# A change to a kernel

A Trainium2 kernel in raw Bass for eight cores. Each change is traced through the code before it is run; then its result is given, and at the end why.

## The inputs

From the reference program:

~~~python
kernel_name = 'mk_adaln_d1_jaxref_1024_45a2c3'
~~~

The reference program's inputs, by name, type and shape, before any split over the cores:

~~~text
L0_attn_X: float32 [8, 2048, 1024]
L0_attn_Wq: float32 [1024, 1024]
L0_attn_Wk: float32 [1024, 1024]
L0_attn_Wv: float32 [1024, 1024]
L0_attn_W_G: float32 [1024, 1024]
L0_attn_W_O: float32 [1024, 1024]
L0_ffn_W1: float32 [1024, 4096]
L0_ffn_b1: float32 [4096]
L0_ffn_quantum_phases: float32 [4096]
L0_ffn_quantum_weights_real: float32 [4096]
L0_ffn_quantum_weights_imag: float32 [4096]
L0_ffn_W2: float32 [4096, 1024]
L0_ffn_b2: float32 [1024]
L0_c: float32 [8, 1024]
L0_wmod: float32 [1024, 6144]
~~~

## The kernel

This version passes the check below. Parts that the changes do not touch are left out, as marked.

~~~python
import numpy as np
import ml_dtypes
from contextlib import ExitStack
import concourse.bass as bass
import concourse.mybir as mybir
from concourse.bass_utils import run_bass_kernel_spmd
F32 = mybir.dt.float32
BF16 = mybir.dt.bfloat16
AF = mybir.ActivationFunctionType
ALU = mybir.AluOpType
AX = mybir.AxisListType
S, D, H, DH = 2048, 1024, 8, 128
# ... lines 13 to 19 left out
GAMMA_C = [float(g ** 128) for g in GAMMAS]
# ... lines 21 to 32 left out
STREAM = [("ca", dk) for dk in range(8)] + [("sa", dk) for dk in range(8)]
# ... lines 34 to 37 left out
ITEM = {key: i for i, key in enumerate(STREAM)}
MODSEG = {"sa": 0, "ca": 1, "ga": 2, "sb": 3, "cb": 4, "gb": 5}
COLUMN = {key: i for i, key in enumerate([(nm, k) for nm in ("ga", "sb", "cb", "gb") for k in range(8)])}
def stream_table():
    slot, nth, behind = [], [], {}
    count, last = [0] * 8, [None] * 8
# ... lines 44 to 50 left out
        last[s] = i
    return slot, nth, behind
def row_slot_table():
    place = {}
    for k in range(8):
        place[("ga", k)] = k
        place[("wo", k)] = k if k < 4 else k + 4
    for nm in ("sb", "cb"):
        for k in range(8):
            place[(nm, k)] = (0, 1, 8, 9)[k % 4]
    for k in range(8):
        place[("gb", k)] = (2, 3, 0, 1)[k % 4]
    table, count = {}, [0] * 12
    for key, slot in place.items():
# ... lines 65 to 70 stand in the diff
    return (first if j < 8 else second), (j % 8) // 4, j % 4
HT_STEP = [[], [], [], [], [], [], [0, 1, 2], [3, 4, 5, 6, 7]]
MOD_STEP = [[], [], [0], [1], [2, 3], [4], [5, 6], [7]]
def bank_table():
    order = [("hT", 0, dk) for dk in range(8)] + [("vg", 0, j) for j in range(16)]
    first = len(order)
    for t in range(NT):
        for j in range(16 if t > 0 else 0):
            order.append(("vg", t, j))
        for s in range(8):
            n = 8 * t + s
            order.append(("q", n))
# ... lines 83 to 87 left out
    for fk in range(32):
# ... lines 89 to 100 left out
    table, count = {}, [0] * 8
# ... lines 102 to 106 left out
def build_program():
# ... lines 108 to 113 left out
    Wo_h = nc.dram_tensor("L0_attn_W_O", [D, D], F32, kind="ExternalInput").ap()
# ... lines 115 to 117 left out
    b2_h = nc.dram_tensor("L0_ffn_b2", [1, D], F32, kind="ExternalInput").ap()
    c_h = nc.dram_tensor("c_row", [1, D], F32, kind="ExternalInput").ap()
    wmT_h = nc.dram_tensor("wmod_T", [6 * D, D], F32, kind="ExternalInput").ap()
# ... lines 121 to 124 left out
    x2_h = nc.dram_tensor("x2_scratch", [S, D], F32).ap()
    out_h = nc.dram_tensor("OUT", [S, D], F32, kind="ExternalOutput").ap()
    BASE = 16512
    def at(name, off, shape, dtype=F32):
        return nc.alloc_sbuf_tensor_at(name, shape, dtype, offset=BASE + off)
# ... lines 130 to 134 left out
    wo = at("wo", 65536, [128, 8, 1024], BF16)
    v_sb = at("v_sb", 81920, [128, 4, 1024], BF16)
    g_sb = at("g_sb", 90112, [128, 4, 1024], BF16)
    gT = [at(f"gT{i}", 98304 + 8192 * i, [128, 8, 512], BF16) for i in range(2)]
# ... lines 139 to 143 left out
    A = 131072
# ... lines 145 to 154 left out
    gated = [at(f"gated{i}", A + 27648 + 1024 * i, [128, 4, 128], BF16) for i in range(3)]
# ... lines 156 to 159 left out
    hpre = at("hpre", 172032, [128, 4, 1024], BF16)
    slots = [at("slot0", 180224, [128, 1024]), at("slot1", 184320, [128, 1024]),
             at("slot2", 122880, [128, 1024]), at("slot3", 126976, [128, 1024])]
    slots += [at(f"slot{4 + i}", A + 8192 + 4096 * i, [128, 1024]) for i in range(4)]
# ... lines 164 to 166 left out
    rows += [at(f"row{8 + i}", 172032 + 4096 * i, [128, 1024]) for i in range(2)]
    rows += [at(f"row{10 + i}", 163840 + 4096 * i, [128, 1024]) for i in range(2)]
# ... lines 169 to 175 stand in the diff
    ga = at("ga", 198656, [128, 1024])
    u_b = [at(f"u{i}", 202752 + 1024 * i, [128, 512], BF16) for i in range(2)]
    t_b = [at(f"t{i}", 204800 + 2048 * i, [128, 512]) for i in range(2)]
    C = 208896
    id_bf = at("id_bf_sb", C, [128, 128], BF16)
    ones = at("ones_sb", C + 256, [128, 128])
    vecs = at("vecs_sb", C + 768, [128, 128])
    cols = at("cols_sb", C + 2592, [128, 17])
    sa_c = at("sa_c", C + 1376, [128, 8])
    ca_c = at("ca_c", C + 1408, [128, 8])
    sb_c = at("sb_c", C + 1440, [128, 8])
    cb_c = at("cb_c", C + 1472, [128, 8])
# ... lines 188 to 191 left out
    keep = at("keep_sb", C + 2688, [128, 128])
    mvA = at("mvA", C + 1984, [128, 4, 2])
    stdA = at("stdA", C + 2016, [128, 4])
    rstdA = at("rstdA", C + 2048, [128, 4])
    st6w = at("st6w", C + 2080, [128, 2, 6])
    mv2 = at("mv2", C + 2144, [128, 16, 2])
    std2 = at("std2", C + 2272, [128, 16])
    rstd2 = at("rstd2", C + 2336, [128, 16])
    ss = at("ss", C + 2400, [128, 2, 4])
    gstd = at("gstd", C + 2432, [128, 2, 4])
    grs = at("grs", C + 2464, [128, 2, 4])
# ... lines 203 to 215 stand in the diff
            return ctx.enter_context(nc.semaphore(name))
        psum = [ctx.enter_context(nc.psum_tensor(f"pb{i}", [128, 512], F32)) for i in range(8)]
# ... lines 218 to 222 left out
        s_b2 = sem("s_b2_loaded")
# ... lines 224 to 226 left out
        s_x0 = [sem(f"s_x0_{c}_loaded") for c in range(4)]
# ... lines 228 to 231 left out
        s_ld = [sem(f"s_slot{i}_loaded") for i in range(8)]
        s_cons = sem("s_stream_item_used")
# ... lines 234 to 236 left out
        s_wvf = [sem(f"s_wvf{k}_loaded") for k in range(8)]
# ... lines 238 to 241 left out
        s_lr = [sem(f"s_row{i}_loaded") for i in range(12)]
# ... lines 243 to 248 left out
        s_v = sem("s_dve_chain")
# ... lines 250 to 258 left out
        s_wg = [sem(f"s_wg{k}_loaded") for k in range(8)]
        s_wqk = [sem(f"s_wqk_head{h}_loaded") for h in range(8)]
        s_w1 = [sem(f"s_w1q{q}_loaded") for q in range(4)]
        s_w2 = [sem(f"s_w2q{q}_loaded") for q in range(4)]
# ... lines 263 to 267 left out
        s_m3 = sem("s_m123_ready")
        s_m4 = sem("s_m4_ready")
        s_mb = sem("s_mb_cast")
        s_mp = sem("s_mp_cast")
        s_av = sem("s_av_mm")
# ... lines 273 to 286 stand in the diff
            b, u = banks[key]
            eng.wait_ge(s_full[b], u + 1)
        def wait_copied(eng, key):
            b, u = banks[key]
            eng.wait_ge(s_free[b], u + 1)
        def bank(key):
            return psum[banks[key][0]]
        def sem_full(key):
            return s_full[banks[key][0]]
        def sem_copied(key):
            return s_free[banks[key][0]]
# ... lines 298 to 303 stand in the diff
                    dst = slots[slot_of[i]]
                    if kind in MODSEG:
                        src = wmT_h[MODSEG[kind] * 1024 + k * 128:MODSEG[kind] * 1024 + (k + 1) * 128, :]
                    elif kind == "x":
# ... lines 308 to 314 stand in the diff
                    sync.dma_start(dst[:, :], src).then_inc(s_ld[slot_of[i]], 16)
                def res_load(n):
# ... lines 317 to 327 stand in the diff
                    if n < 32:
                        wait_copied(sync, ("wo", e // 8, e % 8))
                        dst = x2_h[rows, cs]
# ... lines 331 to 339 stand in the diff
                        last = ("x", 4 * tt + c) if tt < 4 else ("x2", 4 * (tt - 4) + c)
                        sync.wait_ge(s_cons, ITEM[last] + 1)
# ... lines 342 to 347 stand in the diff
                    sync.dma_start_transpose(
                        gT[(n // 8) % 2][:, n % 8, :].rearrange("p (c d) -> p c d", c=4),
                        gated[n % 3][:, :, :].rearrange("p c d -> p (c d)")).then_inc(s_gtr[n % 3], 16)
# ... lines 351 to 368 left out
                for n in range(3):
                    res_load(n)
# ... lines 371 to 373 left out
                    issue(("x", 8 + c))
                for n in range(2, 8):
# ... lines 376 to 381 stand in the diff
                        gated_transposed(6 + g)
                    res_store(g)
# ... lines 384 to 409 left out
                for t in range(NT):
# ... lines 411 to 413 left out
                    for m in range(8):
                        if t < 3 and m == 0:
# ... lines 416 to 423 stand in the diff
                    for dst, src in ((wq, Wq_h), (wk, Wk_h)):
                        gpsimd.dma_start(dst[:, h, :, :], src[h * 128:(h + 1) * 128, :]
                                         ).then_inc(s_wqk[h], 16)
                def centre_right(k):
                    gpsimd.wait_ge(s_vm, k + 1)
                    gpsimd.tensor_tensor(wv[:, k, 512:1024].rearrange("p (h d) -> p h d", h=4),
                                         wvf[k][:, 512:1024].rearrange("p (h d) -> p h d", h=4),
                                         vmean[:, k, 4:8].unsqueeze(2).to_broadcast([128, 4, 128]),
                                         ALU.add).then_inc(s_wvp, 1)
                def row_load(nm, k):
                    slot, _ = row_of[(nm, k)]
                    if nm in MODSEG:
                        src = wmT_h[MODSEG[nm] * 1024 + k * 128:MODSEG[nm] * 1024 + (k + 1) * 128, :]
                    else:
                        src = Wo_h[k * 128:(k + 1) * 128, :]
                    gpsimd.dma_start(rows[slot][:, :], src).then_inc(s_lr[slot], 16)
# ... lines 440 to 477 left out
                for k in range(2):
                    gpsimd.wait_ge(s_wod, WO_ORDER.index(k) + 1)
# ... lines 480 to 494 left out
                wait_full(gpsimd, ("wo", 1, 7))
# ... lines 496 to 502 left out
                    row_load("gb", k)
# ... lines 504 to 510 stand in the diff
                    w1_block(2, h)
                for h in range(8):
                    wait_full(gpsimd, ("w1", 0, h) if h > 0 else ("k", 31))
                    w1_block(3, h)
                gpsimd.wait_ge(s_gated, 32)
# ... lines 516 to 521 stand in the diff
                    w2_block(1, f)
                wait_full(gpsimd, ("wo", 3, 7))
# ... lines 524 to 529 left out
            def _(tensor):
                pos = [0]
# ... lines 532 to 538 left out
                def transposes_h(tt, dk):
                    p = take(("hT", tt, dk))
                    if dk == 0:
                        tensor.wait_ge(s_cons, ITEM[("x", 4 * tt + 3)] + 1)
                    for c in range(4):
                        mm = tensor.matmul(p[:, c * 128:(c + 1) * 128], hpre[:, c, dk * 128:(dk + 1) * 128],
                                           id_bf[:, :], start=True, stop=True)
                    mm.then_inc(sem_full(("hT", tt, dk)), 1)
                def first_transposes():
                    p = [take(("hT", 0, dk)) for dk in range(8)]
                    for c in range(4):
                        tensor.wait_ge(s_x0n, c + 1)
                        for dk in range(8):
# ... lines 552 to 554 left out
                            if c == 3:
                                mm.then_inc(sem_full(("hT", 0, dk)), 1)
                def first_g():
# ... lines 558 to 572 left out
                    for j in range(8):
# ... lines 574 to 577 left out
                        mm.then_inc(sem_full(("vg", 0, j)), 1)
                def first_v():
                    p = {}
                    for dk in range(8):
# ... lines 582 to 587 left out
                        for j in range(8, 16):
# ... lines 589 to 594 left out
                            if dk == 7:
                                mm.then_inc(sem_full(("vg", 0, j)), 1)
# ... lines 597 to 604 left out
                def vg(t, j):
# ... lines 606 to 617 left out
                    mm.then_inc(sem_full(("vg", t, j)), 1)
                def proj(name, wt, n):
# ... lines 620 to 623 left out
                    for dk in range(8):
                        mm = tensor.matmul(p[:, :], wt[:, h, dk, :], hT_of(t)[:, dk, :],
                                           start=(dk == 0), stop=(dk == 7))
                    mm.then_inc(sem_full((name, n)), 1)
                def skt(n):
# ... lines 629 to 638 left out
                    for c in range(4):
                        mm = tensor.matmul(psum[3][:, c * 128:(c + 1) * 128], k[:, c, :], q[:, c, :],
                                           start=True, stop=True)
                    mm.then_inc(s_sc, 1)
                    if n > 0:
                        tensor.wait_ge(s_ktm, n)
                    for c in range(4):
# ... lines 646 to 653 stand in the diff
                            wait_copied(tensor, ("vg", 0, j))
                    if n > 0:
                        if n <= 24:
                            tensor.wait_ge(s_m4, n)
                        else:
                            tensor.wait_ge(s_m3, n)
                    for c in range(4 if n < 24 else 3):
                        mm = tensor.matmul(psum[5][:, c * 128:(c + 1) * 128], ktm[n % 2][:, c, :],
                                           v_sb[:, c, h * 128:(h + 1) * 128], start=True, stop=True)
                    mm.then_inc(s_kv, 1)
                def av(n):
# ... lines 665 to 670 left out
                    if n >= 2:
                        tensor.wait_ge(s_gated, n - 1)
                    for c in range(4):
                        out = p[:, c * 128:(c + 1) * 128]
                        cross = t > 0 or c > 0
                        mm = tensor.matmul(out, abuf[n % 2][:, c, :], v_sb[:, c, h * 128:(h + 1) * 128],
                                           start=True, stop=not cross)
                        if cross:
                            st = mp[:, h, :] if c == 0 else mb[:, c - 1, :]
                            mm = tensor.matmul(out, qring[n % 3][:, c, :], st, start=False, stop=True)
                    mm.then_inc(s_av, 1)
                def out_proj(t, g):
# ... lines 683 to 690 stand in the diff
                        mm = tensor.matmul(p[:, :], gT[t % 2][:, h, c * 128:(c + 1) * 128],
                                           wo[:, h, half * 512:(half + 1) * 512],
                                           start=(h == 0), stop=(h == 7))
                    mm.then_inc(sem_full(("wo", t, g)), 1)
                def tail(t, j):
# ... lines 696 to 706 stand in the diff
                        mm = tensor.matmul(p[:, :], act[:, fk, c * 128:(c + 1) * 128],
                                           w2[fk // 8][:, fk % 8, half * 512:(half + 1) * 512],
                                           start=(first and fk == fks[0]), stop=(last and fk == fks[-1]))
                    return mm
                tensor.wait_ge(s_crow, 16)
                tensor.wait_ge(s_ones, 1)
                for half in range(2):
                    tensor.matmul(psum[6 + half][:, :], ones[0:1, :], c_row[:, half * 512:(half + 1) * 512],
# ... lines 715 to 720 left out
                for t in range(NT):
# ... lines 722 to 726 left out
                    for s in range(8):
                        n = 8 * t + s
                        proj("q", wq, n)
                        if s >= 2 and t > 0:
# ... lines 731 to 736 stand in the diff
                        if s >= 1:
                            kv(n - 1)
# ... lines 739 to 742 left out
                for t in range(NT):
                    for fk in range(32):
# ... lines 745 to 752 left out
                        for dk in range(8):
                            if fk == 0:
                                tensor.wait_ge(s_h2, 8 * (t + 2) + dk + 1)
                            mm = tensor.matmul(p[:, :], w1[q][:, dk, f * 128:(f + 1) * 128], hT0[:, dk, :],
                                               start=(dk == 0), stop=(dk == 7))
                        mm.then_inc(sem_full(("w1", t, fk)), 1)
                        if t == 0 and 10 <= fk < 18:
                            out_proj(3, fk - 10)
                            if fk == 17:
# ... lines 762 to 767 stand in the diff
                        down = []
                        for q in (0, 1):
# ... lines 770 to 775 left out
                        for m in range(8):
                            for q in (2, 3):
# ... lines 778 to 780 left out
                                mm = w2_part(down[m], m, range(8 * q, 8 * q + 8), False, q == 3)
                            mm.then_inc(sem_full(("w2", 0, m)), 1)
                    else:
                        for m in range(8):
                            p = take(("w2", t, m))
                            for q in range(4):
                                if m == 0:
# ... lines 788 to 794 stand in the diff
                    key = ("hT", tt, dk)
                    wait_full(scalar, key)
                    scalar.activation(hT_of(tt)[:, dk, :], bank(key)[:, :], AF.Identity,
                                      bias=sa_c[:, dk:dk + 1], scale=ca_c[:, dk:dk + 1]
                                      ).then_inc(sem_copied(key), 1)
                def modulate(tt, dk):
# ... lines 801 to 806 left out
                    scalar.activation(hT_of(tt)[:, dk, :], hT_of(tt)[:, dk, :], AF.Identity,
                                      bias=bi[:, dk:dk + 1], scale=sc[:, dk:dk + 1]).then_inc(s_h2, 1)
# ... lines 809 to 813 left out
                def first_modulate(dk):
                    scalar.wait_ge(s_cons, ITEM[("sa", dk)] + 1)
                    scalar.wait_ge(s_hc, dk + 1)
                    scalar.activation(hT0[:, dk, :], hT0[:, dk, :], AF.Identity,
                                      bias=sa_c[:, dk:dk + 1], scale=ca_c[:, dk:dk + 1]).then_inc(s_h0, 1)
# ... lines 819 to 829 left out
                def vg_copy(t, j):
                    w, half, c = vg_kind(t, j)
                    key = ("vg", t, j)
                    if t > 0 and j == 8:
                        scalar.wait_ge(s_gated, 8 * t)
                    wait_full(scalar, key)
                    dst = v_sb if w == "v" else g_sb
                    scalar.activation(dst[:, c, half * 512:(half + 1) * 512], bank(key)[:, :],
                                      AF.Copy if w == "v" else AF.Silu).then_inc(sem_copied(key), 1)
                def k_copy(n):
                    key = ("k", n)
# ... lines 841 to 846 stand in the diff
                                      scale=cols[:, n % 8:n % 8 + 1]).then_inc(s_ktm, 1)
                def squares(n):
                    p = psum[6 + n % 2]
# ... lines 850 to 855 left out
                    scalar.activation(gstd[:, n % 2, :], ss[:, n % 2, :], AF.Sqrt,
                                      bias=cols[:, 9 + n % 8:10 + n % 8], scale=1.0 / 128.0
                                      ).then_inc(s_gstd, 1)
                def m4_cast(n):
                    h = n % 8
                    scalar.wait_ge(s_m4, n + 1)
                    scalar.activation(mp[:, h, :], mst[:, h, :], AF.Copy, scale=GAMMA_C[h]
                                      ).then_inc(s_mp, 1)
                def m_cast(n):
                    scalar.wait_ge(s_m3, n + 1)
                    scalar.activation(mb[:, :, :], chain[n % 2][:, :, :], AF.Copy,
                                      scale=GAMMA_C[n % 8]).then_inc(s_mb, 1)
                def ln_std(b):
                    scalar.wait_ge(s_lnv, b)
                    scalar.activation(stdA[:, :], mvA[:, :, 1], AF.Sqrt, bias=cols[:, 8:9]
                                      ).then_inc(s_lns, 1)
                def ln2_std(t):
                    scalar.wait_ge(s_l2v, 4 * (t + 1))
                    scalar.activation(std2[:, 4 * t:4 * t + 4], mv2[:, 4 * t:4 * t + 4, 1], AF.Sqrt,
                                      bias=cols[:, 8:9]).then_inc(s_l2s, 1)
                def tail_before(t, j):
# ... lines 877 to 882 stand in the diff
                        squares(n0 + 6)
                        if t < 3:
                            m4_cast(n0 + 6)
                    elif j == 3:
                        squares(n0 + 7)
                        if t < 3:
                            m4_cast(n0 + 7)
# ... lines 890 to 895 stand in the diff
                scalar.dma_start(vecs[:, :], vec_h).then_inc(s_vecs, 16)
                scalar.dma_start(keep[:, :], cst_h["keep"]).then_inc(s_keep, 16)
                for half in range(2):
                    scalar.wait_ge(s_crm, half + 1)
                    scalar.activation(silu_r[:, half * 512:(half + 1) * 512], psum[6 + half][:, :], AF.Silu
                                      ).then_inc(s_silu, 1)
                scalar.wait_ge(s_cols, 16)
                for c in range(4):
                    scalar.wait_ge(s_x0v, c + 1)
                    scalar.activation(stdA[:, c:c + 1], mvA[:, c, 1:2], AF.Sqrt, bias=cols[:, 8:9]
# ... lines 906 to 922 left out
                for t in range(NT):
# ... lines 924 to 935 left out
                    for s in range(8):
# ... lines 937 to 942 stand in the diff
                            squares(n - 2)
                            if t < 3:
                                m4_cast(n - 2)
                        if t > 0:
# ... lines 947 to 952 stand in the diff
                            for dk in HT_STEP[s]:
# ... lines 954 to 958 left out
                for t in range(NT):
                    for fk in range(32):
# ... lines 961 to 968 left out
                        scalar.activation(u_b[n % 2][:, :], bank(key)[:, :], AF.Sin,
                                          bias=be_c[:, fk:fk + 1], scale=0.1).then_inc(s_sin, 1)
# ... lines 971 to 978 left out
            def _(vector):
# ... lines 980 to 984 left out
                def loaded(key):
                    i = ITEM[key]
                    vector.wait_ge(s_ld[slot_of[i]], 16 * (nth_of[i] + 1))
# ... lines 988 to 1018 left out
                def ln_stats(srcs, part=range(4)):
                    for c in part:
                        x = srcs(c)
                        vector.bn_stats(st6[:, c, 0, :], x[:, 0:512])
                        op = vector.bn_stats(st6[:, c, 1, :], x[:, 512:1024])
                    if 3 not in part:
                        return
                    after(op)
                    for c in range(4):
                        op = vector.bn_aggr(mvA[:, c, :], st6[:, c, :, :])
                    op.then_inc(s_lnv, 1)
                def ln_normalise(b, srcs, used, part=range(4)):
                    if 0 in part:
                        vector.wait_ge(s_lns, b)
                        after(vector.reciprocal(rstdA[:, :], stdA[:, :]))
                        if b <= 2:
                            wait_full(vector, ("hT", b - 1, 7))
                    for c in part:
                        if b == 3:
                            vector.wait_ge(s_tr[c], 16)
                        vector.tensor_scalar(hpre[:, c, :], srcs(c)[:, :], mvA[:, c, 0:1], rstdA[:, c:c + 1],
                                             ALU.subtract, ALU.mult).then_inc(used, 1)
# ... lines 1041 to 1043 left out
                def ln2_normalise(t, c):
# ... lines 1045 to 1047 left out
                    vector.tensor_scalar(hpre[:, c, :], x[:, :], mv2[:, i, 0:1], rstd2[:, i:i + 1],
                                         ALU.subtract, ALU.mult).then_inc(s_cons, 1)
# ... lines 1050 to 1055 left out
                def first_normalise(c):
                    vector.wait_ge(s_x0s, c + 1)
                    after(vector.reciprocal(rstdA[:, c:c + 1], stdA[:, c:c + 1]))
                    vector.tensor_scalar(hpre[:, c, :], x0[c][:, :], mvA[:, c, 0:1], rstdA[:, c:c + 1],
                                         ALU.subtract, ALU.mult).then_inc(s_x0n, 1)
                def first_column(name, dk, dst):
                    x = loaded((name, dk))
                    vector.scalar_tensor_tensor(x[:, :], x[:, :], 1.0, silu_r[:, :], ALU.mult, ALU.mult,
                                                accum_out=dst[:, dk:dk + 1]).then_inc(s_cons, 1)
                    vector.wait_ge(s_cons, ITEM[(name, dk)] + 1)
# ... lines 1066 to 1077 left out
                def mod_column(nm, k, dst):
                    x = row_loaded(nm, k)
                    vector.scalar_tensor_tensor(x[:, :], x[:, :], 1.0, silu_r[:, :], ALU.mult, ALU.mult,
                                                accum_out=dst[:, k:k + 1]).then_inc(s_col, 1)
                def clamp_column(nm, col, dg):
# ... lines 1083 to 1087 left out
                    vector.tensor_mul(dg[:, :, :], id_bf[:, :].unsqueeze(1).to_broadcast([128, 8, 128]),
                                      col[:, :].unsqueeze(2).to_broadcast([128, 8, 128])).then_inc(s_diag, 1)
                def wo_scale(k):
                    x = row_loaded("wo", k)
                    vector.tensor_mul(wo[:, k, :], x[:, :], ga[:, :]).then_inc(s_wod, 1)
                def wv_means(k):
# ... lines 1094 to 1097 left out
                    vector.tensor_scalar(mean, mean, -1.0 / 128.0, None, ALU.mult).then_inc(s_vm, 1)
# ... lines 1099 to 1110 left out
                def second_modulate(dk):
                    key = ("hT", 1, dk)
                    wait_full(vector, key)
                    vector.tensor_scalar(hT1[:, dk, :], bank(key)[:, :], ca_c[:, dk:dk + 1], sa_c[:, dk:dk + 1],
                                         ALU.mult, ALU.add).then_inc(sem_copied(key), 1)
# ... lines 1116 to 1128 left out
                def states(n):
# ... lines 1130 to 1136 left out
                    for c in range(4 if t < 3 else 3):
                        dst = ch[:, c, :] if c < 3 else mst[:, h, :]
# ... lines 1139 to 1141 left out
                        else:
                            src = mst[:, h, :] if c == 0 else ch[:, c - 1, :]
                            op = vector.scalar_tensor_tensor(dst, src, GAMMA_C[h], kv, ALU.mult, ALU.add)
                        if c < 2:
                            after(op)
                        elif c == 2:
                            op.then_inc(s_m3, 1)
                            if t < 3:
                                vector.wait_ge(s_m3, n + 1)
                        else:
                            op.then_inc(s_m4, 1)
                def gate(n):
# ... lines 1154 to 1161 stand in the diff
                                                         grs[:, n % 2, c:c + 1],
                                                         g_sb[:, c, h * 128:(h + 1) * 128],
                                                         ALU.mult, ALU.mult)
# ... lines 1165 to 1173 stand in the diff
                    if g % 2 == 1:
                        after(op)
                        vector.bn_aggr(mv2[:, 4 * t + g // 2, :], st6w[:, :, :]).then_inc(s_l2v, 1)
                def tail(t, j):
                    n0 = 8 * t
                    if j == 0:
                        mask(n0 + 7)
                        if t >= 1:
                            ln2_reciprocal(t - 1)
                    elif j == 1:
                        states(n0 + 7)
# ... lines 1185 to 1187 left out
                def from_stream(t):
                    return lambda c: loaded(("x", 4 * t + c))
                def in_slots(t):
                    return lambda c: slots[slot_of[ITEM[("x", 4 * t + c)]]]
# ... lines 1192 to 1215 left out
                for t in range(NT):
                    for j in range(16 if t > 0 else 0):
# ... lines 1218 to 1232 left out
                        if t == 2:
                            if j == 6:
# ... lines 1235 to 1237 left out
                                ln_normalise(3, in_slots(3), s_cons)
                        if t == 3 and j == 6:
# ... lines 1240 to 1245 left out
                                ln2_normalise(0, c)
                            for k in range(6):
# ... lines 1248 to 1253 stand in the diff
                            states(n - 1)
                        if s >= 2:
# ... lines 1256 to 1269 stand in the diff
                            mod_column("cb", s // 2, cb_c)
                        if t == 3 and s in (1, 3):
                            mod_column("gb", 6 + s // 2, gb_c)
                for t in range(NT):
                    if t == 2:
                        ln2_reciprocal(3)
                    for fk in range(32):
# ... lines 1277 to 1279 left out
                        tb = t_b[n % 2]
# ... lines 1281 to 1283 left out
                        vector.scalar_tensor_tensor(tb[:, :], u_b[n % 2][:, :], ap_c[:, fk:fk + 1],
                                                    bank(key)[:, :], ALU.mult, ALU.add
                                                    ).then_inc(sem_copied(key), 1)
                        wait_copied(vector, key)
                        vector.tensor_scalar(act[:, fk, :], tb[:, :], b1_c[:, fk:fk + 1], 0.0,
                                             ALU.add, ALU.max).then_inc(s_act, 1)
                        if t == 0 and 10 <= fk < 18:
                            residual(3, fk - 10)
                        if t == 0 and fk == 4:
# ... lines 1293 to 1299 stand in the diff
                        if 1 <= t < 3 and fk in (20, 22, 24, 26):
                            ln2_normalise(t + 1, (fk - 20) // 2)
# ... lines 1302 to 1311 stand in the diff
                        wait_copied(vector, key)
                        vector.tensor_add(xr[:, :], xr[:, :], tb[:, :]).then_inc(s_outr, 1)
# ... lines 1314 to 1348 left out
~~~

## The check

Each version is built for the chip and then run in the instruction-level simulator with its race detector on. The run must end, and the outputs must be finite and agree with the reference within bounds. A version can fail by a data race, a semaphore race, a deadlock, NaN or inf, wrong values, a read of memory that it has not written, or a refusal by the build. The simulator fills memory that was never written with NaN and refuses most reads of bytes that still belong to an earlier tile.

## Change 1, to the kernel above

~~~diff
--- before.py
+++ after.py
@@ -65,6 +65,11 @@
         table[key] = (slot, count[slot])
         count[slot] += 1
     return table
+def xres_table():
+    place = [n % 5 if n < 32 else (n - 32) % 3 for n in range(64)]
+    return place, [place[:n].count(place[n]) for n in range(64)]
+GT_BY_PE = [n for n in range(32) if n // 8 in (0, 3)]
+GT_BY_DMA = [n for n in range(32) if n not in GT_BY_PE]
 WO_ORDER = (4, 5, 0, 1, 2, 3, 6, 7)
 def vg_kind(t, j):
     first, second = ("g", "v") if t == 0 else ("v", "g")
@@ -169,7 +174,7 @@
     wvf = [at(f"wvf{k}", 65536 + 4096 * k if k < 4 else 98304 + 4096 * (k - 4), [128, 1024])
            for k in range(8)]
     diag = [at("diag0", 77824, [128, 8, 128]), at("diag1", 194560, [128, 8, 128])]
-    xres = [at(f"xres{i}", 188416 + 2048 * i, [128, 512]) for i in range(3)]
+    xres = [at(f"xres{i}", 188416 + 2048 * i if i < 3 else 192512 + 2048 * i, [128, 512]) for i in range(5)]
     quant = at("quant", 188416, [128, 6, 96])
     gb = at("gb", 194560, [128, 1024])
     gbb2 = at("gbb2", 198656, [128, 1024])
@@ -203,13 +208,15 @@
     vmean = at("vmean", A + 31744, [128, 8, 8])
     gb_c = at("gb_c", C + 2496, [128, 8])
     sgn_c = at("sgn_c", C + 2528, [128, 8])
-    dummy = at("dummy", C + 2560, [128, 2])
+    dummy = at("dummy", C + 2560, [128, 8])
+    nmrA = dummy[:, 4:8]
     b1_c = vecs[:, 0:32]
     hbuf = [hT0, hT1]
     def hT_of(tt):
         return hbuf[tt % 2] if tt < 4 else hT0
     slot_of, nth_of, behind = stream_table()
     row_of = row_slot_table()
+    xr_of, xr_nth = xres_table()
     banks, order = bank_table()
     with ExitStack() as ctx:
         def sem(name):
@@ -273,14 +280,17 @@
         s_gsq = sem("s_gn_squares")
         s_gstd = sem("s_gn_std")
         s_gated = sem("s_gated_ready")
-        s_xl = [sem(f"s_xres{i}_loaded") for i in range(3)]
-        s_st = [sem(f"s_xres{i}_stored") for i in range(3)]
+        s_xl = [sem(f"s_xres{i}_loaded") for i in range(5)]
+        s_st = [sem(f"s_xres{i}_stored") for i in range(5)]
+        s_nmr = sem("s_ln_offset_ready")
         s_l2v = sem("s_ln2_var_ready")
         s_l2s = sem("s_ln2_std_ready")
         s_sin = sem("s_sin_ready")
         s_act = sem("s_act_ready")
         s_outr = sem("s_out_ready")
         s_tr = [sem(f"s_hpre{c}_transposed") for c in range(4)]
+        s_gtp = sem("s_gated_transposed_mm")
+        s_gtc = sem("s_gated_transposed_copied")
         s_gtr = [sem(f"s_gated{i}_transposed") for i in range(3)]
         s_h2 = sem("s_h_modulated_in_place")
         def wait_full(eng, key):
@@ -298,6 +308,8 @@
         with nc.Block("blk") as blk:
             @blk.sync
             def _(sync):
+                def stored(n):
+                    sync.wait_ge(s_st[xr_of[n]], 16 * (xr_nth[n] + 1))
                 def issue(key):
                     kind, k = key
                     i = ITEM[key]
@@ -308,7 +320,7 @@
                         src = X_h[k * 128:(k + 1) * 128, :]
                     else:
                         for e in (2 * k, 2 * k + 1):
-                            sync.wait_ge(s_st[e % 3], 16 * (e // 3 + 1))
+                            stored(e)
                         src = x2_h[k * 128:(k + 1) * 128, :]
                     if i in behind:
                         sync.wait_ge(s_cons, behind[i] + 1)
@@ -317,11 +329,11 @@
                     e = n % 32
                     rows, cs = slice((e // 2) * 128, (e // 2 + 1) * 128), slice((e % 2) * 512, (e % 2 + 1) * 512)
                     if n >= 32:
-                        sync.wait_ge(s_st[e % 3], 16 * (e // 3 + 1))
+                        stored(e)
                         src = x2_h[rows, cs]
                     else:
                         src = X_h[rows, cs]
-                    sync.dma_start(xres[n % 3][:, :], src).then_inc(s_xl[n % 3], 16)
+                    sync.dma_start(xres[xr_of[n]][:, :], src).then_inc(s_xl[xr_of[n]], 16)
                 def res_store(n):
                     e = n % 32
                     rows, cs = slice((e // 2) * 128, (e // 2 + 1) * 128), slice((e % 2) * 512, (e % 2 + 1) * 512)
@@ -331,9 +343,17 @@
                     else:
                         sync.wait_ge(s_outr, e + 1)
                         dst = out_h[rows, cs]
-                    sync.dma_start(dst, xres[n % 3][:, :]).then_inc(s_st[n % 3], 16)
-                    if 3 <= n + 2 < 64:
-                        sync.wait_ge(s_st[(n - 1) % 3], 16 * ((n - 1) // 3 + 1))
+                    sync.dma_start(dst, xres[xr_of[n]][:, :]).then_inc(s_st[xr_of[n]], 16)
+                    if 5 <= n + 3 < 32:
+                        stored(n - 2)
+                        res_load(n + 3)
+                    elif n == 31:
+                        for m in (30, 31, 27):
+                            stored(m)
+                        for m in range(32, 35):
+                            res_load(m)
+                    elif 35 <= n + 2 < 64:
+                        stored(n - 1)
                         res_load(n + 2)
                 def transposed(tt):
                     for c in range(4):
@@ -342,6 +362,8 @@
                         sync.dma_start_transpose(hT_of(tt)[:, :, c * 128:(c + 1) * 128], hpre[:, c, :]
                                                  ).then_inc(s_tr[c], 16)
                 def gated_transposed(n):
+                    if n not in GT_BY_DMA:
+                        return
                     sync.wait_ge(s_gated, n + 1)
                     if n % 8 == 0 and n >= 16:
                         wait_full(sync, ("wo", n // 8 - 2, 7))
@@ -376,6 +398,8 @@
                     gated_transposed(n)
                 wait_full(sync, ("k", 7))
                 sync.wait_ge(s_wod, 8)
+                for n in (3, 4):
+                    res_load(n)
                 transposed(2)
                 for g in range(8):
                     if g >= 2:
@@ -416,8 +440,8 @@
                             wait_full(sync, ("w1", t, 31))
                             transposed(5 + t)
                         res_store(32 + 8 * t + m)
-                for i in range(3):
-                    sync.wait_ge(s_st[i], 16 * len(range(i, 64, 3)))
+                for n in range(61, 64):
+                    stored(n)
             @blk.gpsimd
             def _(gpsimd):
                 def head_weights(h):
@@ -504,7 +528,6 @@
                 for dk in range(8):
                     wait_full(gpsimd, ("vg", 3, 7 + dk))
                     w1_block(0, dk)
-                gpsimd.dma_start(gbb2[:, :], b2_h.to_broadcast([128, D])).then_inc(s_b2, 16)
                 for h in range(8):
                     wait_full(gpsimd, ("q", 24 + h))
                     w1_block(1, h)
@@ -516,6 +539,9 @@
                 for f in range(8):
                     wait_full(gpsimd, ("w1", 0, f + 8))
                     w2_block(0, f)
+                for n in (28, 29):
+                    gpsimd.wait_ge(s_st[xr_of[n]], 16 * (xr_nth[n] + 1))
+                gpsimd.dma_start(gbb2[:, :], b2_h.to_broadcast([128, D])).then_inc(s_b2, 16)
                 gpsimd.wait_ge(s_cons, ITEM[("x2", 7)] + 1)
                 for f in range(8):
                     wait_full(gpsimd, ("w1", 0, f + 16))
@@ -646,8 +672,25 @@
                         mm = tensor.matmul(psum[4][:, c * 128:(c + 1) * 128], k[:, c, :], id_bf[:, :],
                                            start=True, stop=True)
                     mm.then_inc(s_ktp, 1)
+                moved = [0]
+                def gt(n):
+                    tensor.wait_ge(s_gated, n + 1)
+                    if moved[0] > 0:
+                        tensor.wait_ge(s_gtc, moved[0])
+                    moved[0] += 1
+                    last = min(n + 1, 8 * (n // 8) + 7)
+                    if n < 24:
+                        tensor.wait_ge(s_m4, last + 1)
+                    else:
+                        tensor.wait_ge(s_m3, last + 1)
+                    for c in range(4):
+                        mm = tensor.matmul(psum[5][:, c * 128:(c + 1) * 128], gated[n % 3][:, c, :], id_bf[:, :],
+                                           start=True, stop=True)
+                    mm.then_inc(s_gtp, 1)
                 def kv(n):
                     h = n % 8
+                    if moved[0] > 0:
+                        tensor.wait_ge(s_gtc, moved[0])
                     tensor.wait_ge(s_ktm, n + 1)
                     if n == 0:
                         for j in range(8, 16):
@@ -683,8 +726,12 @@
                     c, half = g // 2, g % 2
                     p = take(("wo", t, g))
                     if g == 0:
-                        for i in range(3):
-                            tensor.wait_ge(s_gtr[i], 16 * len(range(i, 8 * t + 8, 3)))
+                        if 8 * t in GT_BY_PE:
+                            tensor.wait_ge(s_gtc, GT_BY_PE.index(8 * t + 7) + 1)
+                        else:
+                            for i in range(3):
+                                tensor.wait_ge(s_gtr[i], 16 * len([n for n in GT_BY_DMA
+                                                                   if n % 3 == i and n < 8 * t + 8]))
                         if t == 0:
                             tensor.wait_ge(s_wod, 8)
                     for h in range(8):
@@ -696,11 +743,17 @@
                     n0 = 8 * t
                     if j == 0:
                         skt(n0 + 7)
+                        if n0 in GT_BY_PE:
+                            gt(n0 + 5)
                     elif j == 1:
                         av(n0 + 6)
                         kv(n0 + 7)
                     elif j == 3:
                         av(n0 + 7)
+                        if n0 in GT_BY_PE:
+                            gt(n0 + 6)
+                    elif j == 6 and n0 in GT_BY_PE:
+                        gt(n0 + 7)
                 def w2_part(p, m, fks, first, last):
                     c, half = m // 2, m % 2
                     for fk in fks:
@@ -731,6 +784,8 @@
                             av(n - 2)
                         if s >= 1:
                             skt(n - 1)
+                        if s >= 3 and n in GT_BY_PE:
+                            gt(n - 3)
                         proj("k", wk, n)
                         if s >= 2 and t == 0:
                             av(n - 2)
@@ -762,6 +817,7 @@
                                 tensor.wait_ge(s_mask, 32)
                                 tensor.wait_ge(s_ktm, 32)
                                 tensor.wait_ge(s_m3, 32)
+                                tensor.wait_ge(s_gtc, len(GT_BY_PE))
                                 tensor.wait_ge(s_gated, 32)
                                 tensor.wait_ge(s_rowc, 4)
                     if t == 0:
@@ -788,7 +844,7 @@
                                     tensor.wait_ge(s_act, 32 * t + 8 * q + 8)
                                 mm = w2_part(p, m, range(8 * q, 8 * q + 8), q == 0, q == 3)
                             mm.then_inc(sem_full(("w2", t, m)), 1)
-                assert pos[0] == len(order)
+                assert pos[0] == len(order) and moved[0] == len(GT_BY_PE)
             @blk.scalar
             def _(scalar):
                 def hT_copy(tt, dk):
@@ -841,6 +897,9 @@
                     wait_full(scalar, key)
                     scalar.activation(kring[n % 2][:, :, :], bank(key)[:, :], AF.Copy
                                       ).then_inc(sem_copied(key), 1)
+                def gt_copy(n):
+                    scalar.wait_ge(s_gtp, GT_BY_PE.index(n) + 1)
+                    scalar.activation(gT[(n // 8) % 2][:, n % 8, :], psum[5][:, :], AF.Copy).then_inc(s_gtc, 1)
                 def ktm_copy(n):
                     scalar.wait_ge(s_ktp, n + 1)
                     scalar.activation(ktm[n % 2][:, :, :], psum[4][:, :], AF.Copy,
@@ -877,6 +936,8 @@
                     n0 = 8 * t
                     if j == 0:
                         ktm_copy(n0 + 7)
+                        if n0 in GT_BY_PE:
+                            gt_copy(n0 + 5)
                         if t >= 1:
                             ln2_std(t - 1)
                     elif j == 1:
@@ -890,6 +951,8 @@
                 def tail_behind(t, j):
                     if j == 1:
                         m_cast(8 * t + 7)
+                    if j in (3, 6) and 8 * t in GT_BY_PE:
+                        gt_copy(8 * t + 5 + j // 3)
                 scalar.dma_start(c_row[:, :], c_h).then_inc(s_crow, 16)
                 scalar.dma_start(cols[:, :], cst_h["cols"]).then_inc(s_cols, 16)
                 scalar.dma_start(id_bf[:, :], cst_h["id_bf"]).then_inc(s_id, 16)
@@ -937,6 +1000,8 @@
                         n = 8 * t + s
                         if s >= 1:
                             ktm_copy(n - 1)
+                        if s >= 3 and n in GT_BY_PE:
+                            gt_copy(n - 3)
                         if t == 0:
                             k_copy(n)
                         if s >= 2:
@@ -947,6 +1012,13 @@
                             k_copy(n)
                         if t == 0 and s == 4:
                             ln_std(1)
+                        if t == 0 and s == 5:
+                            scalar.wait_ge(s_nmr, 1)
+                            scalar.wait_ge(s_cons, ITEM[("x", 5)] + 1)
+                            for c in (2, 3):
+                                scalar.activation(hpre[:, c, :], slots[slot_of[ITEM[("x", 4 + c)]]][:, :],
+                                                  AF.Identity, bias=nmrA[:, c:c + 1], scale=rstdA[:, c:c + 1]
+                                                  ).then_inc(s_cons, 1)
                         if s >= 1:
                             m_cast(n - 1)
                         if t == 0:
@@ -1154,8 +1226,11 @@
                     h = n % 8
                     vector.wait_ge(s_gstd, n + 1)
                     after(vector.reciprocal(grs[:, n % 2, :], gstd[:, n % 2, :]))
-                    if n >= 3:
-                        vector.wait_ge(s_gtr[n % 3], 16 * (n // 3))
+                    if n >= 3 and n - 3 in GT_BY_PE:
+                        vector.wait_ge(s_gtp, GT_BY_PE.index(n - 3) + 1)
+                    elif n >= 3:
+                        vector.wait_ge(s_gtr[n % 3], 16 * len([m for m in GT_BY_DMA
+                                                               if m % 3 == n % 3 and m < n]))
                     for c in range(4):
                         op = vector.scalar_tensor_tensor(gated[n % 3][:, c, :],
                                                          psum[6 + n % 2][:, c * 128:(c + 1) * 128],
@@ -1165,9 +1240,9 @@
                     op.then_inc(s_gated, 1)
                 def residual(t, g):
                     key, n = ("wo", t, g), 8 * t + g
-                    xr = xres[n % 3]
+                    xr = xres[xr_of[n]]
                     wait_full(vector, key)
-                    vector.wait_ge(s_xl[n % 3], 16 * (n // 3 + 1))
+                    vector.wait_ge(s_xl[xr_of[n]], 16 * (xr_nth[n] + 1))
                     vector.tensor_add(xr[:, :], bank(key)[:, :], xr[:, :]).then_inc(sem_copied(key), 1)
                     wait_copied(vector, key)
                     op = vector.bn_stats(st6w[:, g % 2, :], xr[:, :])
@@ -1248,6 +1323,12 @@
                                 mod_column("gb", k, gb_c)
                     for s in range(8):
                         n = 8 * t + s
+                        if t == 0 and 1 <= s <= 4:
+                            ln_stats(from_stream(1), [s - 1])
+                        if t == 0 and s == 5:
+                            ln_normalise(1, in_slots(1), s_cons, [0, 1])
+                            vector.scalar_tensor_tensor(nmrA, mvA[:, :, 0], -1.0, rstdA[:, :],
+                                                        ALU.mult, ALU.mult).then_inc(s_nmr, 1)
                         q_copy(n)
                         if s >= 1:
                             mask(n - 1)
@@ -1256,14 +1337,10 @@
                             gate(n - 2)
                         if t > 0:
                             residual(t - 1, s)
-                        if t == 0 and 1 <= s <= 3:
-                            ln_stats(from_stream(1), ([0], [1], [2, 3])[s - 1])
                         if t == 0:
                             for dk in HT_STEP[s]:
                                 if dk % 2 == 1:
                                     second_modulate(dk)
-                        if t == 0 and 4 <= s <= 5:
-                            ln_normalise(1, in_slots(1), s_cons, ([0, 1], [2, 3])[s - 4])
                         if t == 1 and s % 2 == 1:
                             mod_column("sb", s // 2, sb_c)
                         if t == 2 and s % 2 == 1:
@@ -1293,7 +1370,7 @@
                             clamp_column("gb", gb_c, diag[1])
                         if t == 0 and 5 <= fk < 9:
                             ln2_normalise(1, fk - 5)
-                        if t == 0 and fk == 20:
+                        if t == 0 and fk == 27:
                             vector.wait_ge(s_b2, 16)
                             vector.wait_ge(s_rowc, 4)
                             vector.tensor_mul(gbb2[:, :], gbb2[:, :], gb[:, :]).then_inc(s_gbb2, 1)
@@ -1302,10 +1379,10 @@
                     for m in range(8):
                         key, e = ("w2", t, m), 8 * t + m
                         n, cs = 32 + e, slice((m % 2) * 512, (m % 2 + 1) * 512)
-                        tb, xr = t_b[m % 2], xres[n % 3]
+                        tb, xr = t_b[m % 2], xres[xr_of[n]]
                         if e == 0:
                             vector.wait_ge(s_gbb2, 1)
-                        vector.wait_ge(s_xl[n % 3], 16 * (n // 3 + 1))
+                        vector.wait_ge(s_xl[xr_of[n]], 16 * (xr_nth[n] + 1))
                         after(vector.tensor_add(xr[:, :], xr[:, :], gbb2[:, cs]))
                         wait_full(vector, key)
                         vector.tensor_mul(tb[:, :], bank(key)[:, :], gb[:, cs]).then_inc(sem_copied(key), 1)
~~~

### Trace

**Step 1. The hunks in order.**
- `xres_table`, `GT_BY_PE` (0..7, 24..31), `GT_BY_DMA` (8..23): new tables.
- `xres` grows to five buffers; 3 and 4 sit at 198656 and 200704.
- `dummy` grows to [128, 8]; `nmrA` is its columns 4..7.
- New semaphores: `s_nmr`, `s_gtp`, `s_gtc`, two more each in `s_xl` and `s_st`.
- Sync: `stored`, new `res_store` prefetch, `gated_transposed` skips PE items, `res_load` 3 and 4 after `s_wod` 8, new final waits.
- GpSimd: the `gbb2` load moves behind stores 28 and 29.
- Tensor: `gt(n)` writes `psum[5]`; `kv`, `out_proj`, `tail` and the fk 17 waits change.
- Scalar: `gt_copy`, and normalisation of `hpre` c = 2, 3 in t = 0, s = 5.
- Vector: `gate` waits, `residual` indices, `ln_stats`/`ln_normalise` placement, `gbb2` multiply moved from fk 20 to fk 27.

**Step 2. Bytes.** `xres[3]` is 198656..200704 and `xres[4]` is 200704..202752, where `u0` begins. Both lie over `ga` and `gbb2`. `dummy` is C+2560..C+2592; `sgn_c` ends at C+2560 and `cols` begins at C+2592. Nothing overlaps there. Other uses of `dummy` are in left-out lines.

**Step 3. Can loads 3 and 4 overwrite `ga` while it is read?** The printed reader is `wo_scale`, with eight `s_wod` increments. Sync executes `sync.wait_ge(s_wod, 8)` immediately before loading 3 and 4. That closes the early end. At the late end, slots 3 and 4 have last users 28 and 29, since n ≥ 32 uses only slots 0..2. Slot 3 holds 3, 8, 13, 18, 23, 28, so the GpSimd wait is 96, its final value; slot 4 is the same. Only then does `gbb2` arrive.

**Step 4. Ring arithmetic.**
- n = 2: `stored(0)`, then load 5 into slot 0.
- n = 28: `stored(26)`, load 31; both are slot 1.
- n = 29 and 30: no branch matches.
- n = 31: waits 30 (slot 0), 31 (slot 1), 27 (slot 2), then loads 32, 33, 34 into 0, 1, 2.
- n = 32: nothing.
- n = 33: `stored(32)`, load 35 into slot 0.
- n = 61: `stored(60)`, load 63.

The final waits 61, 62, 63 cover slots 2, 0, 1. Each reload waits for the preceding store of that slot, so two DMAs in flight never share one slot's count. Reads of `x2_h` go through `stored(e)` for every e.

**Step 5. Does the later `gbb2` load close a cycle?** Vector waits `s_b2` at t = 0, fk 27. The load needs stores 28 and 29, whose residuals run at fk 14 and 15. The preceding GpSimd blocks wait up to `("w1", 0, 15)`. Vector has passed all of that by fk 27. Sync lines between the stores are partly left out, but x2 items 4..7 are consumed at fk 5..8, and items 12..15 need the last stores themselves. No printed wait leads back to fk 27.

**Step 6. Bank 5: `gt` against `kv` and `states`.** At t = 0, s = 3, n = 3, Tensor issues `skt(2)`, `gt(0)`, the k projection, `av(1)`, `kv(2)`. The last earlier `kv` is `kv(1)`. In `gt(0)`, `last` = 1 and the wait is `s_m4 >= 2`, raised after `states(1)` reads its fourth slice. At s = 7, `gt(4)` has `last` = 5 and `kv(6)` follows. In the tail, `gt(5)` waits for `states(6)`; `kv(7)` waits `s_gtc >= 6`; `gt(6)` and `gt(7)` wait for `states(7)`. For t = 3 `s_m3` is right, because `states` ends at c = 2. `tensor.wait_ge(s_gtc, moved[0])` keeps the next write off a bank ScalarE is reading. The Trainium skill makes any two engines on one bank and quadrant a collision; these waits separate all three.

**Step 7. Values and operands of `gt`.** The stationary operand is `gated[:, c, :]`, tokens by d, against the identity: the output is d by tokens at columns c·128, the layout the DMA transpose gave. Each slice is a single `start=True, stop=True` matmul, so nothing accumulates across slices. `gt_copy` moves [128, 512] float32 to bf16 at `gT[...][:, n % 8, :]`.

**Step 8. Are `gT` and `gated` overwritten too soon?** For t = 3, `gT[1]` was read by `out_proj(1, ·)`, issued during t = 2; the Trainium skill says matmuls complete in program order, so `s_gtp` for 24 follows those reads. `gT[0]` at t = 2 still waits for `("wo", 0, 7)`. `out_proj(0)` waits 8 on `s_gtc`, `out_proj(3)` waits 16. For `gated`: `gate(3)` waits `s_gtp` 1; `gate(8)` waits 6; `gate(11)` waits 16 on `s_gtr[2]` for item 8; `gate(24)` waits 80 for 9, 12, 15, 18, 21; `gate(27)` waits `s_gtp` 9. All agree.

**Step 9. Can `gt` deadlock?** `gt(n-3)` at step s needs `gate(n-3)` and `states(n-2)`. Vector does both in step s-1, before `residual`; they need `av(n-3)` and `kv(n-2)`, which Tensor issued in step s-1, and ScalarE's `squares(n-3)`, also of step s-1. ScalarE's copy precedes `kv(n-1)`, which waits for it. In the tail the copies come at j = 0, 3, 6, matching Tensor. Whether `tail(3, 6)` is called is in left-out lines; `moved[0] == len(GT_BY_PE)` would stop the build otherwise. Before later use of bank 5, fk 17 waits `s_gtc` 16.

**Step 10. The split normalisation.** Statistics run one tile at each of s = 1..4; aggregation happens in the call holding c = 3, before ScalarE's `ln_std(1)` at s = 4 can complete. At s = 5 Vector takes the reciprocal under `after`, writes c = 0, 1, then `nmrA = -mean · rstd`, and raises `s_nmr`. ScalarE computes `x · rstd - mean · rstd`, the same value. Its bias and scale are [128, 1] operands, which ACTIVATE takes.

**Step 11. Who orders those accesses?** Vector had already waited for the two slot loads and for `("hT", 0, 7)`, so `s_nmr` carries both to ScalarE. `hpre` also overlays `row8` and `row9`; the printed step loop has no `wo_scale`, and where those run is left out. Could `s_cons` be met by mixed increments? ScalarE waits for `ITEM[("x", 5)] + 1` before adding items 6 and 7. Vector's next reuse of `rstdA` comes after `second_modulate`, which waits on transposes gated by item 7. That closes the count and the overwrite.

**Step 12. Weighing.** No printed access lacks an order. What remains lies unseen: the last tail's j range and other uses of `dummy`. The riskiest new access is `gt` writing `psum[5]` between `kv` calls; `tensor.wait_ge(s_m4, last + 1)` and the `s_gtc` wait in `kv` close it. The forecast is that the version passes.

Verdict before the run: it passes the check (chance of passing: 85 in 100).

### Result

The version failed with a data race.

~~~text
RaceCondition: Single-core race (core 0)
WRITE(gbb2_127) without proper synchronization with prior op READ(xres4_124) which is DVE instruction #660, but this WRITE is only synchronized with DVE instructions through #659. The current op is SDMA packets on SWDGE queue 0 (qPoolDynamic) engines 0,1,2,3,4,5,6,7,8,9,10,11,12,13,14,15 (#104 on engine 0).
Prior Instruction I-8535 : DVE BNStats out=[dt.float32@st6w_149_set+6:[[12, 128], [1, 6]]] in=[dt.float32@xres4_124_set:[[512, 128], [1, 512]]]  update:S[s_dve_chain]++1
Current Instruction I-877 :  PL DMACopy out=[dt.float32@gbb2_127_set:[[1024, 128], [1, 1024]]] in=[dt.float32@L0_ffn_b2_set:[[0, 128], [1, 1024]]] queue=qPoolDynamic mode=Copy oob_is_err=True cce_op=AluOpType.bypass single_packet=False ant_dge_precooked=False  update:S[s_b2_loaded]+=16
~~~

## Trying a fix

The write is I-877, the `gbb2` load. The prior read is I-8535, DVE #660: `bn_stats` on `xres[4]`, last used by n = 29. `residual` signals `sem_copied` at the `tensor_add` before it, so the awaited store 29 covers DVE only through #659. Adding buffers 3 and 4 under the load, with only stores 28 and 29 awaited for them, exposed this. The repair must order that read before the load. `bn_aggr` at t = 3, g = 5 waits for it and raises `s_l2v` to 12 + 3 = 15; statistics for 28 precede it. The new n = 31 branch has the same slip: load 33 takes slot 1, last read by `bn_stats` for 31. Sync there needs count 16. These waits are wanted only at the two reuses; other reloads follow a later `tensor_add`.

~~~diff
--- before.py
+++ after.py
@@ -349,4 +349,5 @@
                         res_load(n + 3)
                     elif n == 31:
+                        sync.wait_ge(s_l2v, 16)
                         for m in (30, 31, 27):
                             stored(m)
@@ -540,4 +541,5 @@
                     wait_full(gpsimd, ("w1", 0, f + 8))
                     w2_block(0, f)
+                gpsimd.wait_ge(s_l2v, 15)
                 for n in (28, 29):
                     gpsimd.wait_ge(s_st[xr_of[n]], 16 * (xr_nth[n] + 1))
~~~

Counts 15 and 16 come from DVE after the statistics reads, so both overwrites gain an order. Increment 16 follows 15 on DVE, so the GpSimd wait is not mixed. `residual` raises them right after the additions that the stores already need, so no new cycle appears. The stores stay awaited. The remaining risk is a later fault in a left-out line, such as another reader of the shared bytes. Chance of passing: 88 in 100.

The patched version passed the check.

The pass shows that GpSimd's wait for 15 removes the reported race; it does not prove the Sync wait for 16, which no run tested alone, and the patched version was not run on a chip. The patch cures the fault and keeps all of the change; the two reuses only start after the aggregates. Waiting for the aggregate before each odd item's store in `res_store` would cover both, with more order than needed.

## Why change 1 failed

The rule comes from the code and the message: a semaphore orders only work up to its increment.

Before the change, `res_store(n)` waited for item n's add and then refilled the slot of n - 1, so that add came after the earlier `bn_stats`. The three buffers also ended at 194560, below `gbb2` at 198656, so the `gbb2` load reused none of their bytes; the two added buffers made it a reuse, wherever the load stands.

On a chip the order would rest on timing. The Trainium skill puts about 2 µs of fixed cost on a DMA, so the short read probably ends first; nothing guarantees it.

The trace in hindsight. Step 3 went wrong: "Slot 3 holds 3, 8, 13, 18, 23, 28 ... Only then does `gbb2` arrive." Its counts of 96 are right, but it took a completed store as the end of every use of the buffer. The printed `residual` has one more reader after the increment that releases the store.

Step 4's sentence "Each reload waits for the preceding store of that slot" holds for the stores and their counts, but the step leaves out the same kind of reader before load 33. The new prefetch at `n + 3` keeps the old protection, since the store of item n waits for a later add than the slot's last reader; the `n == 31` branch loses it for slot 1.

Step 12's "No printed access lacks an order" does not hold either. The patched version adds the two missing orders and leaves every store wait in place.

To carry over: when a buffer is reused sooner, or by another queue, list every reader after the last write and check that the wait covers an increment at or after each one, for a compute reader on a compute instruction or a drain of its engine; of the buffer's compute readers, a store's completion covers only those that its engine had waited for or drained, directly or through other waits, when it issued the store.
